# Self-attention loop: when the K/V head-group splits run on the scalar and vector engines, and where the last probability-value product sits among the query-projection matmuls

A Trainium2 kernel in raw Bass, reviewed for correctness before it was run.

## The reference

~~~python
import numpy as np
import jax
import jax.numpy as jnp
def _softmax(x, axis=-1):
    return jax.nn.softmax(x, axis=axis)
def _gelu(x):
    return jax.nn.gelu(x, approximate=True)
def _silu(x):
    return jax.nn.silu(x)
def _sigmoid(x):
    return jax.nn.sigmoid(x)
def _layernorm(x, axis=-1, eps=1e-05):
    m = jnp.mean(x, axis=axis, keepdims=True)
    v = jnp.var(x, axis=axis, keepdims=True)
    return (x - m) / jnp.sqrt(v + eps)
def _scatter_add(tgt, idx, src, axis=0):
    return tgt.at[idx].add(src)
def _segment_sum(src, seg, n):
    return jax.ops.segment_sum(src, seg, n)
kernel_name = 'mk_decoder_preln_d1_seqx_r8_1fa57f'
def setup_inputs(seed: int=0):
    np.random.seed(seed)
    _w = jnp.asarray
    def _rec_inputs():
        import jax
        import jax.numpy as jnp
        _rk = jax.random.key(seed)
        x = 7.22e-05 + 1 * jax.random.normal(jax.random.fold_in(_rk, 1), (8, 128, 512), jnp.float32)
        _lenS = 128 - jax.random.randint(jax.random.fold_in(_rk, 7), (8,), 0, max(1, 128 // 4) + 1, jnp.int32)
        _lenS2 = 128 - jax.random.randint(jax.random.fold_in(_rk, 8), (8,), 0, max(1, 128 // 4) + 1, jnp.int32)
        _ctx_4096P = jax.random.normal(jax.random.fold_in(_rk, 11), (8, 16, 512), jnp.float32)
        _ctx_4096c = jax.random.dirichlet(jax.random.fold_in(_rk, 511), 0.3 * jnp.ones((16,), jnp.float32), (8, 128))
        _ctx_4096t = jnp.einsum('bsk,bkd->bsd', _ctx_4096c, _ctx_4096P)
        _ctx_4096t = _ctx_4096t * jax.lax.rsqrt(jnp.mean(jnp.square(_ctx_4096t)) + 1e-12) * 0.953939
        ctx_4096 = 4.13588e-05 + 0.999923 * (_ctx_4096t + 0.3 * jax.random.normal(jax.random.fold_in(_rk, 611), (8, 128, 512), jnp.float32))
        _validS = jnp.arange(128)[None, :] < _lenS[:, None]
        _validS2 = jnp.arange(128)[None, :] < _lenS2[:, None]
        _causal = jnp.tril(jnp.ones((128, 128), dtype=bool))
        mask_BxSxS2_bk0 = jnp.logical_not(jnp.broadcast_to(_validS2[:, None, :], (8, 128, 128)))
        return (x, ctx_4096, mask_BxSxS2_bk0)
    x, ctx_4096, mask_BxSxS2_bk0 = _rec_inputs()
    def _L0_attn_setup():
        import jax, jax.numpy as jnp
        import numpy as np
        import math
        DIM, NH, NKV, HD = (512, 32, 8, 128)
        BLOCK, NBLK, TOPK = (32, 128, 16)
        def apply_rope(x, cos, sin):
            b, l, h, d = x.shape
            xr = x.reshape(b, l, h, d // 2, 2)
            xe, xo = (xr[..., 0], xr[..., 1])
            c = cos[None, :, None, :]
            s = sin[None, :, None, :]
            oe = xe * c - xo * s
            oo = xe * s + xo * c
            return jnp.stack([oe, oo], axis=-1).reshape(b, l, h, d)
        key = jax.random.key(seed)
        ks = jax.random.split(key, 8)
        x = jax.random.normal(ks[0], (1, 1, DIM), dtype=jnp.float32)
        start_pos = 512
        inv_freq = 1.0 / 500000.0 ** (np.arange(0, HD, 2, dtype=np.float32) / HD)
        ang = np.float32(start_pos) * inv_freq
        freqs_cos = jnp.asarray(np.cos(ang))[None, :]
        freqs_sin = jnp.asarray(np.sin(ang))[None, :]
        sc = 0.02
        wq = jax.random.normal(ks[1], (NH * HD, DIM), dtype=jnp.float32) * sc
        wk = jax.random.normal(ks[2], (NKV * HD, DIM), dtype=jnp.float32) * sc
        wv = jax.random.normal(ks[3], (NKV * HD, DIM), dtype=jnp.float32) * sc
        wo = jax.random.normal(ks[4], (DIM, NH * HD), dtype=jnp.float32) * sc
        k_cache = jax.random.normal(ks[5], (NBLK, BLOCK, NKV, HD), dtype=jnp.float32)
        v_cache = jax.random.normal(ks[6], (NBLK, BLOCK, NKV, HD), dtype=jnp.float32)
        block_idx = jnp.sort(jax.random.randint(ks[7], (TOPK,), 0, NBLK, dtype=jnp.int32))
        return {'x': x, 'freqs_cos': freqs_cos, 'freqs_sin': freqs_sin, 'wq': wq, 'wk': wk, 'wv': wv, 'wo': wo, 'k_cache': k_cache, 'v_cache': v_cache, 'block_idx': block_idx}
    _L0_attn_all = _L0_attn_setup()
    _L0_attn_in = {k: v for k, v in _L0_attn_all.items() if k in ('freqs_cos', 'freqs_sin', 'wq', 'wk', 'wv', 'wo', 'k_cache', 'v_cache', 'block_idx')}
    del _L0_attn_all
    def _L0_xattn_setup():
        import jax, jax.numpy as jnp
        import numpy as np
        B, LQ, LK, D, H, DH = (2, 128, 128, 512, 32, 128)
        EPS = 1e-05
        def _rmsnorm(x, weight):
            var = jnp.mean(jnp.square(x), axis=-1, keepdims=True)
            return x * jax.lax.rsqrt(var + EPS) * weight
        key = jax.random.key(seed)
        ks = jax.random.split(key, 8)
        scale = 0.02
        return {'hidden_states': jax.random.normal(ks[0], (B, LQ, D), jnp.float32), 'key_value_states': jax.random.normal(ks[1], (B, LK, D), jnp.float32), 'attention_mask': jax.random.randint(ks[2], (B, LQ, LK), 0, 2) > 0, 'position_bias': jax.random.normal(ks[3], (H, LQ, LK), jnp.float32), 'ln_weight': jnp.ones((D,), jnp.float32), 'w_q': jax.random.normal(ks[4], (H * DH, D), jnp.float32) * scale, 'w_k': jax.random.normal(ks[5], (H * DH, D), jnp.float32) * scale, 'w_v': jax.random.normal(ks[6], (H * DH, D), jnp.float32) * scale, 'w_out': jax.random.normal(ks[7], (D, H * DH), jnp.float32) * scale}
    _L0_xattn_all = _L0_xattn_setup()
    _L0_xattn_in = {k: v for k, v in _L0_xattn_all.items() if k in ('position_bias', 'ln_weight', 'w_q', 'w_k', 'w_v', 'w_out')}
    del _L0_xattn_all
    def _L0_ffn_setup():
        import jax, jax.numpy as jnp
        import numpy as np
        D_MODEL = 512
        D_FF = 4 * D_MODEL
        B, S = (2, 256)
        key = jax.random.key(seed)
        kx, k1, kb1, k2, kb2 = jax.random.split(key, 5)
        s1 = 1.0 / np.sqrt(D_MODEL)
        s2 = 1.0 / np.sqrt(D_FF)
        return {'x': jax.random.normal(kx, (B, S, D_MODEL), dtype=jnp.float32), 'W1': jax.random.normal(k1, (D_MODEL, D_FF), dtype=jnp.float32) * s1, 'b1': jax.random.normal(kb1, (D_FF,), dtype=jnp.float32) * 0.01, 'W2': jax.random.normal(k2, (D_FF, D_MODEL), dtype=jnp.float32) * s2, 'b2': jax.random.normal(kb2, (D_MODEL,), dtype=jnp.float32) * 0.01}
    _L0_ffn_all = _L0_ffn_setup()
    _L0_ffn_in = {k: v for k, v in _L0_ffn_all.items() if k in ('W1', 'b1', 'W2', 'b2')}
    del _L0_ffn_all
    return {'x': x, 'ctx_4096': ctx_4096, 'mask_BxSxS2_bk0': mask_BxSxS2_bk0, 'L0_attn_freqs_cos': _L0_attn_in['freqs_cos'], 'L0_attn_freqs_sin': _L0_attn_in['freqs_sin'], 'L0_attn_wq': _L0_attn_in['wq'], 'L0_attn_wk': _L0_attn_in['wk'], 'L0_attn_wv': _L0_attn_in['wv'], 'L0_attn_wo': _L0_attn_in['wo'], 'L0_attn_k_cache': _L0_attn_in['k_cache'], 'L0_attn_v_cache': _L0_attn_in['v_cache'], 'L0_attn_block_idx': _L0_attn_in['block_idx'], 'L0_xattn_position_bias': _L0_xattn_in['position_bias'], 'L0_xattn_ln_weight': _L0_xattn_in['ln_weight'], 'L0_xattn_w_q': _L0_xattn_in['w_q'], 'L0_xattn_w_k': _L0_xattn_in['w_k'], 'L0_xattn_w_v': _L0_xattn_in['w_v'], 'L0_xattn_w_out': _L0_xattn_in['w_out'], 'L0_ffn_W1': _L0_ffn_in['W1'], 'L0_ffn_b1': _L0_ffn_in['b1'], 'L0_ffn_W2': _L0_ffn_in['W2'], 'L0_ffn_b2': _L0_ffn_in['b2']}
def reference(x, ctx_4096, mask_BxSxS2_bk0, L0_attn_freqs_cos, L0_attn_freqs_sin, L0_attn_wq, L0_attn_wk, L0_attn_wv, L0_attn_wo, L0_attn_k_cache, L0_attn_v_cache, L0_attn_block_idx, L0_xattn_position_bias, L0_xattn_ln_weight, L0_xattn_w_q, L0_xattn_w_k, L0_xattn_w_v, L0_xattn_w_out, L0_ffn_W1, L0_ffn_b1, L0_ffn_W2, L0_ffn_b2):
    import jax
    import jax.numpy as jnp
    def _L0_attn_ref(x, freqs_cos, freqs_sin, wq, wk, wv, wo, k_cache, v_cache, block_idx):
        import jax, jax.numpy as jnp
        import numpy as np
        import math
        DIM, NH, NKV, HD = (512, 32, 8, 128)
        BLOCK, NBLK, TOPK = (32, 128, 16)
        def apply_rope(x, cos, sin):
            b, l, h, d = x.shape
            xr = x.reshape(b, l, h, d // 2, 2)
            xe, xo = (xr[..., 0], xr[..., 1])
            c = cos[None, :, None, :]
            s = sin[None, :, None, :]
            oe = xe * c - xo * s
            oo = xe * s + xo * c
            return jnp.stack([oe, oo], axis=-1).reshape(b, l, h, d)
        b, l, _ = x.shape
        n_rep = NH // NKV
        q = (x @ wq.T).reshape(b, l, NH, HD)
        k = (x @ wk.T).reshape(b, l, NKV, HD)
        v = (x @ wv.T).reshape(b, l, NKV, HD)
        q = apply_rope(q, freqs_cos, freqs_sin)
        k = apply_rope(k, freqs_cos, freqs_sin)
        k_sel = k_cache[block_idx].reshape(-1, NKV, HD)
        v_sel = v_cache[block_idx].reshape(-1, NKV, HD)
        k_full = jnp.concatenate([k_sel, k[0]], axis=0)
        v_full = jnp.concatenate([v_sel, v[0]], axis=0)
        k_full = jnp.repeat(k_full.transpose(1, 0, 2)[None], n_rep, axis=1)
        v_full = jnp.repeat(v_full.transpose(1, 0, 2)[None], n_rep, axis=1)
        qh = q.transpose(0, 2, 1, 3)
        scores = jnp.einsum('bhld,bhtd->bhlt', qh, k_full) / math.sqrt(HD)
        attn = jax.nn.softmax(scores, axis=-1)
        out = jnp.einsum('bhlt,bhtd->bhld', attn, v_full)
        out = out.transpose(0, 2, 1, 3).reshape(b, l, NH * HD)
        return out @ wo.T
    def _L0_xattn_ref(hidden_states, key_value_states, attention_mask, position_bias, ln_weight, w_q, w_k, w_v, w_out):
        import jax, jax.numpy as jnp
        import numpy as np
        B, LQ, LK, D, H, DH = (2, 128, 128, 512, 32, 128)
        EPS = 1e-05
        def _rmsnorm(x, weight):
            var = jnp.mean(jnp.square(x), axis=-1, keepdims=True)
            return x * jax.lax.rsqrt(var + EPS) * weight
        x = _rmsnorm(hidden_states, ln_weight)
        b, lq, _ = x.shape
        lk = key_value_states.shape[1]
        h_q = (x @ w_q.T).reshape(b, lq, H, DH)
        h_k = (key_value_states @ w_k.T).reshape(b, lk, H, DH)
        h_v = (key_value_states @ w_v.T).reshape(b, lk, H, DH)
        score = jnp.einsum('bqhd,bkhd->bhqk', h_q, h_k)
        score = score + position_bias[None]
        m = attention_mask[:, None]
        score = jnp.where(m, score, -jnp.inf)
        score = jax.nn.softmax(score, axis=-1)
        score = jnp.where(m, score, 0.0)
        attn = jnp.einsum('bhqk,bkhd->bqhd', score, h_v).reshape(b, lq, H * DH)
        out = attn @ w_out.T
        return hidden_states + out
    def _L0_ffn_ref(x, W1, b1, W2, b2):
        import jax, jax.numpy as jnp
        import numpy as np
        D_MODEL = 512
        D_FF = 4 * D_MODEL
        B, S = (2, 256)
        orig_shape = x.shape
        flat_x = x.reshape(-1, D_MODEL)
        h = jax.nn.gelu(flat_x @ W1 + b1)
        y = h @ W2
        y = jnp.nan_to_num(y, nan=0.0, posinf=0.0, neginf=0.0)
        return y.reshape(orig_shape) + b2
    x = x + _L0_attn_ref(_layernorm(x, axis=-1), L0_attn_freqs_cos, L0_attn_freqs_sin, L0_attn_wq, L0_attn_wk, L0_attn_wv, L0_attn_wo, L0_attn_k_cache, L0_attn_v_cache, L0_attn_block_idx)
    x = x + _L0_xattn_ref(_layernorm(x, axis=-1), ctx_4096, mask_BxSxS2_bk0, L0_xattn_position_bias, L0_xattn_ln_weight, L0_xattn_w_q, L0_xattn_w_k, L0_xattn_w_v, L0_xattn_w_out)
    x = x + _L0_ffn_ref(_layernorm(x, axis=-1), L0_ffn_W1, L0_ffn_b1, L0_ffn_W2, L0_ffn_b2)
    return x
_drawn_inputs = setup_inputs
def setup_inputs(seed=0):
    import zlib
    import numpy as np
    out = dict(_drawn_inputs(seed))
    spreads = {'L0_xattn_ln_weight': (1.0, 0.6)}
    factors = {'L0_attn_freqs_cos': 2.672,
     'L0_attn_freqs_sin': 3.798,
     'L0_attn_wk': 8.0,
     'L0_attn_wv': 5.979,
     'L0_ffn_b1': 36.181,
     'L0_ffn_b2': 25.298,
     'L0_attn_k_cache': 8.0,
     'L0_attn_v_cache': 8.0}
    for name, (base, spread) in spreads.items():
        noise = np.random.default_rng([zlib.crc32(name.encode()), seed]).standard_normal(out[name].shape)
        drawn = base * np.exp(spread * noise) if base else spread * noise
        out[name] = jnp.asarray(drawn.astype(out[name].dtype))
    for name, factor in factors.items():
        out[name] = (out[name] * factor).astype(out[name].dtype)
    return out
~~~

## The kernel before

This version passed the check below.

Parts that the change does not touch are left out, as marked.

~~~python
from contextlib import ExitStack
import concourse.bass as bass
from concourse import mybir
F32 = mybir.dt.float32
F32R = mybir.dt.float32r
U8 = mybir.dt.uint8
I32 = mybir.dt.int32
ALU = mybir.AluOpType
ACT = mybir.ActivationFunctionType
AX_X = mybir.AxisListType.X
P = 128
B, D = 8, 512
C = D // P
TOK = B * P
HALF = TOK // 2
NH, NKV = 32, 8
REP = NH // NKV
TOPK, BLOCK, NBLK = 16, 32, 128
T = TOPK * BLOCK + P
KT = T // P
KB = T // BLOCK
TH = T // 2
FF = 4 * D
NF = FF // P
UNITS = 2 * NH
FUNITS = 2 * NF
SCALE = float(P) ** -0.5
EPS = 1e-5
NEG = -1e30
def decoder_layer(nc, x, ctxT, mask, fcos, fsin, wq, wk, wv, wo, kc, vc, bidx,
                  xbias, lnw, xwq, xwk, xwv, xwo, w1, b1, w2, b2, out):
    with ExitStack() as ctx:
        def sb(stack, name, shape, dt=F32):
            return stack.enter_context(nc.sbuf_tensor(name, shape, dt))
        def pair(stack, name, shape):
            return sb(stack, name + "_hi", shape, F32R), sb(stack, name + "_lo", shape, F32R)
        def sem(name):
            return ctx.enter_context(nc.semaphore(name))
# ... lines 39 to 119 left out
        bank = ctx.enter_context(nc.psum_tensor("bank", [P, 8, 512], F32))
# ... lines 121 to 126 left out
        L = {}
# ... lines 128 to 171 left out
        def _(sp):
# ... lines 173 to 215 left out
            for ch in range(C):
# ... lines 217 to 219 left out
                elif ch >= 2:
                    sp.wait_ge(s_clo, ch - 1)
                sp.dma_start(c_raw[:, ch % 2, :], ctxT[:, ch, :]).then_inc(s_ctx[ch % 2], 16)
            sp.wait_ge(a["S"], LAST1)
            sp.dma_start(xwk_raw[:, 0], xwk[0]).then_inc(s_xraw["k"][0], 16)
# ... lines 225 to 297 left out
        def _(pool):
# ... lines 299 to 307 left out
            def rotate(h, hp, loads):
# ... lines 309 to 320 left out
                return last
            def split_wq(h, hp, loads, first=False):
                rotate(None if first else h, hp, loads).then_inc(a_rot1, 1)
                pool.wait_ge(a_rot1, h + 1)
                g.tensor_tensor(wq_rot[:, :, :], wq_cos[:, :, :], wq_sin[:, :, :], ALU.add).then_inc(a["rot"], 1)
                pool.wait_ge(a["wqhi"], h + 1)
                pool.wait_ge(a["rot"], h + 1)
                g.tensor_tensor(wq_lo[:, hp], wq_rot[:, :, :], wq_hi[:, hp], ALU.subtract).then_inc(a["wqlo"], 1)
            def split_lo(dst, raw, hi, hi_sem, h, lo_sem):
                pool.wait_ge(hi_sem, h + 1)
# ... lines 331 to 407 left out
            for b in range(B):
                pool.wait_ge(f["acc"], 4 * FUNITS - (4 if b < 4 else 0) - 3 + b % 4)
                if b == 0:
                    pool.wait_ge(s_xb, B)
                g.tensor_tensor(ysum[:, b, :], yacc[:, b, :], xacc[:, b, :], ALU.add).then_inc(f["sum"], 1)
        @block.scalar
        def _(act):
# ... lines 415 to 417 left out
            def ln_sqrt(p, cnt):
                tiles = slice(4 * ((cnt - 1) // (2 if p == 2 else 1)), 4 * ((cnt - 1) // (2 if p == 2 else 1)) + 4)
                act.wait_ge(L[p, "stat"], cnt)
                s.activation(nrm[:, 1, tiles], nrm[:, 0, tiles], ACT.Sqrt).then_inc(L[p, "sqrt"], 1)
# ... lines 422 to 437 left out
            def kv_evac(m):
                if m < 2:
                    act.wait_ge(s_ktr, m + 1)
                    for g_ in range(4):
                        last = copy(K_all[:, TOPK:KB, 4 * m + g_, :],
                                    bank[:, 6, g_ * P:(g_ + 1) * P].rearrange("p (b t) -> p b t", t=BLOCK))
                else:
                    act.wait_ge(s_kvmm, m + 1)
                    last = copy(V_all[:, KT - 1, (m - 2) * D:(m - 1) * D], bank[:, 4 + m % 2, :])
                last.then_inc(s_kvev, 1)
            def wq_split(h, hp):
                act.wait_ge(a["rot"], h + 1)
                copy(wq_hi[:, hp], wq_rot[:, :, :]).then_inc(a["wqhi"], 1)
            def raw_split(hi, raw, in_sem, loads, out_sem):
                act.wait_ge(in_sem, loads)
                copy(hi, raw).then_inc(out_sem, 1)
            def kv_group(grp, slot):
                act.wait_ge(s_kcache, 16 * TOPK)
                act.wait_ge(s_vcache, 16 * TOPK)
                copy(K_hi[:, slot].rearrange("p (b t) -> p b t", t=BLOCK), K_all[:, :, grp, :]).then_inc(a["Khi"], 1)
                copy(V_hi[:, slot], V_all[:, :, bass.ds(grp * P, P)] if not isinstance(grp, int)
                     else V_all[:, :, grp * P:(grp + 1) * P]).then_inc(a["Vhi"], 1)
            def exps(n, slot, i):
                act.wait_ge(a["max"], 4 * n + i + 1)
                s.activation(prob[:, slot, i, :].rearrange("p (a t) -> p a t", a=2), S_bank[i % 2], ACT.Exp,
                             bias=negmax[:, slot, i:i + 1], scale=1.0,
                             accum_out=rowsum[:, slot, i:i + 1]).then_inc(a["exp"], 1)
            def q_evac(n, k, cnt):
                act.wait_ge(a["q"], cnt)
                copy(q_hi[:, k], M_bank).then_inc(a["qhi"], 1)
            ln_sqrt(1, 1)
            wq_split(0, 0)
# ... lines 470 to 489 left out
            act.wait_ge(s_kvev, 4)
            kv_group(0, 0)
            for i in range(4):
                exps(0, 0, i)
            def a_step(it, u):
                n, k = it * 8 + u, u % 2
                h, hp = it * 4 + u // 2, (u // 2) % 2
                static = isinstance(n, int)
                more1, more2 = (not static or n + 1 < UNITS), (not static or n + 2 < UNITS)
                if not (static and n == 0):
                    act.wait_ge(a["pv"], n)
                    copy(oT_hi[:, :], O_bank).then_inc(a["oThi"], 1)
                for j in range(KT):
                    if j == 0:
                        if more1:
                            exps(n + 1, 1 - k, 0)
                        if more2:
                            act.wait_ge(a["q"], n + 3)
                            copy(q_hi[:, k], M_bank).then_inc(a["qhi"], 1)
                    if static and n == UNITS - 1 and j == 3:
                        raw_split(xwv_hi[:, :, :], xwv_raw[:, :, :], s_xvraw, 16, c["vwhi"])
                        for h_ in range(2):
                            raw_split(xwk_hi[:, h_], xwk_raw[:, h_], s_xraw["k"][h_], 16, c["kwhi"])
                            raw_split(xwq_hi[:, h_], xwq_raw[:, h_], s_xraw["q"][h_], 16, c["qwhi"])
                    act.wait_ge(a["tr"], KT * n + j + 1)
                    copy(pT_hi[:, j, :], T_bank[j % 2 if k == 0 else (j + 1) % 2]).then_inc(a["pThi"], 1)
                    if 0 < j < 4 and more1:
                        exps(n + 1, 1 - k, j)
                if k == 0 and (not static or h + 2 < NH):
                    wq_split(h + 2, hp)
                if k == 1 and (not static or h + 1 < NH):
                    raw_split(wo_hi[:, 1 - hp], wo_raw[:, 1 - hp], s_woraw[1 - hp],
                              (it * 2 + (u // 2 + 1) // 2 + 1) * 16, a["wohi"])
                if u % 4 == 1 and (not static or n // 4 + 1 < UNITS // 4):
                    kv_group(it + (u // 4 + 1) // 2, (u // 4 + 1) % 2)
                if static and UNITS - 6 <= n < UNITS - 2:
                    ch = n - (UNITS - 6)
                    act.wait_ge(s_ctx[ch % 2], 16 * (ch // 2 + 1))
                    copy(cT_hi[:, ch, :], c_raw[:, ch % 2, :]).then_inc(s_chi, 1)
            a_step(0, 0)
            with act.Fori(0, 7) as it:
                for u in range(1, 9):
                    a_step(it, u)
            for u in range(1, 8):
                a_step(7, u)
            act.wait_ge(a["pv"], UNITS)
            copy(oT_hi[:, :], O_bank).then_inc(a["oThi"], 1)
            def k_evac(n, k, cnt):
                act.wait_ge(c["k"], cnt)
                copy(xk[:, k, :, 0, :], XK_bank.rearrange("p (t n) -> p t n", t=4)).then_inc(c["khi"], 1)
            def xq_evac(n, k, cnt):
                act.wait_ge(c["q"], cnt)
                copy(xq_hi[:, k], XQ_bank).then_inc(c["qhi"], 1)
            def c_exps(n, slot):
                for i in range(4):
                    act.wait_ge(c["max"], n + 1)
                    s.activation(xprob[:, slot, i, :], xscore[:, slot, i, :], ACT.Exp,
                                 bias=negmax[:, slot, i:i + 1], scale=1.0,
                                 accum_out=rowsum[:, slot, i:i + 1]).then_inc(c["exp"], 1)
            def residual(half):
                for b in range(4 * half, 4 * half + 4):
# ... lines 551 to 576 left out
            def c_step(it, u):
                n, k = it * 4 + u, u % 2
                h, hp = it * 2 + u // 2, (u // 2) % 2
                static = isinstance(n, int)
                more1, more2 = (not static or n + 1 < UNITS), (not static or n + 2 < UNITS)
                act.wait_ge(c["tr"], n + 1)
                copy(xpT[:, :, 0, :], XT_bank.rearrange("p (t n) -> p t n", t=4)).then_inc(c["pThi"], 1)
# ... lines 584 to 586 left out
                if vs:
                    vhalf = 1 if u % 4 == 0 else 0
                    cnt = (it + u // 4) * 4 + (2 if vhalf else 4)
                    v_evac(vhalf, 0, cnt + 1)
                if more1:
                    c_exps(n + 1, 1 - k)
                if more2:
                    act.wait_ge(c["q"], n + 3)
                    copy(xq_hi[:, k], XQ_bank).then_inc(c["qhi"], 1)
# ... lines 596 to 600 left out
                copy(xoT_hi[:, k].rearrange("p (t n) -> p t n", t=4), xo[:, 1]).then_inc(c["oThi"], 1)
                if more2:
                    k_evac(n + 2, k, n + 3)
                if k == 0 and (not static or h + 2 < NH):
# ... lines 605 to 653 left out
        def _(dve):
# ... lines 655 to 667 left out
            def ln_stats(half):
                for b in range(4 * half, 4 * half + 4):
                    last = v.bn_stats(stats[:, b, :], xacc[:, b, :])
                link(last)
            def layernorm(p, xn, half, meanwhile=None):
                sl = slice(4 * half, 4 * half + 4)
                cnt = (2 if p == 2 else 1) * half
                for b in range(4 * half, 4 * half + 4):
                    last = v.bn_aggr(meanvar[:, b, :], stats[:, b, :])
                link(last)
                v.tensor_scalar(nrm[:, 0, sl], meanvar[:, sl, 1], EPS, None, ALU.add).then_inc(L[p, "stat"], 1)
                if p == 2:
                    for b in range(4 * half, 4 * half + 4):
                        v.scalar_tensor_tensor(xn[:, b, :], xacc[:, b, :], meanvar[:, b, 0:1], lnw_sb[:, :],
                                               ALU.subtract, ALU.mult).then_inc(s_xl, 1)
                if meanwhile:
                    meanwhile()
                newton(p, cnt + 1, sl, 5)
                if p == 2:
                    link(v.tensor_tensor(nrm[:, 6, sl], nrm[:, 5, sl], nrm[:, 5, sl], ALU.mult))
                    link(v.tensor_tensor(nrm[:, 6, sl], nrm[:, 6, sl], meanvar[:, sl, 1], ALU.mult))
                    v.tensor_scalar(nrm[:, 0, sl], nrm[:, 6, sl], EPS, None, ALU.add).then_inc(L[p, "stat"], 1)
                    newton(p, cnt + 2, sl, 7)
                    v.tensor_scalar(nrm[:, 8, sl], nrm[:, 5, sl], 1.0, None, ALU.add)
                    v.scalar_tensor_tensor(nrm[:, 9, sl], meanvar[:, sl, 0], -1.0, nrm[:, 5, sl],
                                           ALU.mult, ALU.mult)
                    v.tensor_tensor(nrm[:, 6, sl], nrm[:, 5, sl], nrm[:, 7, sl], ALU.mult).then_inc(s_factor, 1)
                else:
                    for b in range(4 * half, 4 * half + 4):
                        v.tensor_scalar(xn[:, b, :], xacc[:, b, :], meanvar[:, b, 0:1],
# ... lines 698 to 706 left out
            link(v.tensor_copy(rope[:, 1, 64:P], rope[:, 1, 0:64]))
            link(v.tensor_scalar(rope[:, 1, 0:64], rope[:, 1, 0:64], -1.0, None, ALU.mult))
            v.tensor_scalar(ropeq[:, :, :], rope[:, :, :], SCALE, None, ALU.mult).then_inc(s_rope, 1)
            for half in range(2):
                for b in range(4 * half, 4 * half + 4):
# ... lines 712 to 718 left out
                v.tensor_tensor(kv_stage[m % 2][1][:, :, :], kv_raw[:, m % 2], kv_stage[m % 2][0][:, :, :],
                                ALU.subtract).then_inc(s_kvlo, 1)
            def k_rope(m):
                dve.wait_ge(s_kvmm, m + 1)
                src = bank[:, 4 + m % 2, :].rearrange("p (g e n) -> p g e n", g=4, e=2)
                t_cos = knew[:, 0, :].rearrange("p (g e n) -> p g e n", g=4, e=2)
                t_sin = knew[:, 1, :].rearrange("p (g e n) -> p g e n", g=4, e=2)
                if m:
                    dve.wait_ge(s_ktr, m)
                for e in range(2):
                    cos = rope[:, 0, e * 64:(e + 1) * 64].unsqueeze(1).to_broadcast([P, 4, 64])
                    sin = rope[:, 1, e * 64:(e + 1) * 64].unsqueeze(1).to_broadcast([P, 4, 64])
                    v.tensor_tensor(t_cos[:, :, e, :], src[:, :, e, :], cos, ALU.mult)
                    last = v.tensor_tensor(t_sin[:, :, e, :], src[:, :, 1 - e, :], sin, ALU.mult)
                link(last)
                v.tensor_tensor(knew[:, 2, :], knew[:, 0, :], knew[:, 1, :], ALU.add).then_inc(s_knew, 1)
            def q_lo_evac(k, cnt):
                dve.wait_ge(a["qhi"], cnt)
                v.tensor_tensor(q_lo[:, k], M_bank, q_hi[:, k], ALU.subtract).then_inc(a["qlo"], 1)
            kv_split(0)
            q_lo_evac(0, 1)
            ln_lo(1, 1)
            kv_split(1)
            q_lo_evac(1, 2)
            for m in range(2, 4):
                k_rope(m - 2)
                kv_split(m)
            def kv_group(grp, slot, cnt):
                dve.wait_ge(a["Khi"], cnt)
                v.tensor_tensor(K_lo[:, slot].rearrange("p (b t) -> p b t", t=BLOCK), K_all[:, :, grp, :],
                                K_hi[:, slot].rearrange("p (b t) -> p b t", t=BLOCK),
                                ALU.subtract).then_inc(a["Klo"], 1)
                dve.wait_ge(a["Vhi"], cnt)
                v.tensor_tensor(V_lo[:, slot], V_all[:, :, bass.ds(grp * P, P)] if not isinstance(grp, int)
                                else V_all[:, :, grp * P:(grp + 1) * P],
                                V_hi[:, slot], ALU.subtract).then_inc(a["Vlo"], 1)
            def maxes(n, slot, i):
                dve.wait_ge(a["S"], 4 * n + i + 1)
                v.tensor_reduce(negmax[:, slot, i:i + 1], S_bank[i % 2], mybir.AxisListType.XY, ALU.max,
                                negate=True).then_inc(a["max"], 1)
            def out_lo(n):
                dve.wait_ge(a["oThi"], n)
                v.tensor_tensor(oT_lo[:, :], O_bank, oT_hi[:, :], ALU.subtract).then_inc(a["oTlo"], 1)
            def accumulate(sems, m, k, half, i, M, cnt):
                dve.wait_ge(sems["wo"], 4 * m + i + 1)
                v.scalar_tensor_tensor(xacc[:, 4 * half + i, :], M, rinv[:, k, i:i + 1],
                                       xacc[:, 4 * half + i, :], ALU.mult, ALU.add).then_inc(sems["y"], 1)
            kv_group(0, 0, 1)
            for i in range(4):
                maxes(0, 0, i)
            def a_step(it, u):
                n, k = it * 8 + u, u % 2
                static = isinstance(n, int)
                more1, more2 = (not static or n + 1 < UNITS), (not static or n + 2 < UNITS)
                first = static and n == 0
                for j in range(KT):
                    if j < 4 and more1:
                        maxes(n + 1, 1 - k, j)
                    if j == 0:
                        if not first:
                            out_lo(n)
                        dve.wait_ge(a["exp"], 4 * n + 4)
                        v.reciprocal(rinv[:, k, :], rowsum[:, k, :]).then_inc(a["rinv"], 1)
                        if more2:
                            dve.wait_ge(a["qhi"], n + 3)
                            v.tensor_tensor(q_lo[:, k], M_bank, q_hi[:, k], ALU.subtract).then_inc(a["qlo"], 1)
                    elif not first:
                        if j == 1:
                            dve.wait_ge(a["rinv"], n)
                        accumulate(a, n - 1, 1 - k, 1 - k, j - 1, M_bank, None)
                    dve.wait_ge(a["pThi"], KT * n + j + 1)
                    v.tensor_tensor(pT_lo[:, j, :], T_bank[j % 2 if k == 0 else (j + 1) % 2], pT_hi[:, j, :],
                                    ALU.subtract).then_inc(a["pTlo"], 1)
                if u % 4 == 1 and (not static or n // 4 + 1 < UNITS // 4):
                    kv_group(it + (u // 4 + 1) // 2, (u // 4 + 1) % 2, it * 2 + u // 4 + 2)
            a_step(0, 0)
            with dve.Fori(0, 7) as it:
                for u in range(1, 9):
                    a_step(it, u)
            for u in range(1, 8):
                a_step(7, u)
            out_lo(UNITS)
            dve.wait_ge(a["rinv"], UNITS)
            dve.wait_ge(a["y"], LAST1 - 4)
            ln_stats(0)
            for i in range(4):
                accumulate(a, UNITS - 1, 1, 1, i, bank[:, i, :], None)
            def v_evac(half, j, cnt):
                dve.wait_ge(c["vhi"], cnt)
                v.tensor_tensor(xV_lo[:, half, 2 * j:2 * j + 2, :], XV_bank.rearrange("p (t n) -> p t n", t=2),
                                xV_hi[:, half, 2 * j:2 * j + 2, :], ALU.subtract).then_inc(c["vlo"], 1)
            def xq_lo_evac(k, cnt):
                dve.wait_ge(c["qhi"], cnt)
                v.tensor_tensor(xq_lo[:, k], XQ_bank, xq_hi[:, k], ALU.subtract).then_inc(c["qlo"], 1)
            def xk_lo_evac(k, cnt):
                dve.wait_ge(c["khi"], cnt)
                v.tensor_tensor(xk[:, k, :, 1, :], XK_bank.rearrange("p (t n) -> p t n", t=4), xk[:, k, :, 0, :],
                                ALU.subtract).then_inc(c["klo"], 1)
            dve.wait_ge(s_lnw, 16)
            layernorm(2, xn2, 0, meanwhile=lambda: v_evac(0, 0, 1))
            dve.wait_ge(a["y"], LAST1)
            ln_stats(1)
# ... lines 821 to 823 left out
            v_evac(1, 0, 3)
            layernorm(2, xn2, 1, meanwhile=lambda: xk_lo_evac(1, 2))
            xq_lo_evac(0, 1)
            ln_lo(2, 1)
            def c_score(n, slot, half):
                dve.wait_ge(c["S"], n + 1)
                dve.wait_ge(c["comb"], n + 1)
                v.tensor_tensor(xscore[:, slot], XS_bank[:, :, 0:P], comb[:, half], ALU.add).then_inc(c_s1, 1)
                dve.wait_ge(c_s1, n + 1)
                v.tensor_tensor(xscore[:, slot], XS_bank[:, :, P:2 * P], xscore[:, slot], ALU.add)\
                 .then_inc(c["score"], 1)
                dve.wait_ge(c["score"], n + 1)
                v.tensor_reduce(negmax[:, slot, :], xscore[:, slot], AX_X, ALU.max, negate=True)\
                 .then_inc(c["max"], 1)
            c_score(0, 0, 0)
# ... lines 839 to 842 left out
            def c_step(it, u):
                n, k = it * 4 + u, u % 2
                static = isinstance(n, int)
                more1, more2 = (not static or n + 1 < UNITS), (not static or n + 2 < UNITS)
                first = static and n == 0
                def acc(i):
                    if not first:
                        accumulate(c, n - 1, 1 - k, 1 - k, i, (XW_last if static and not more2 else XW_bank)[i], None)
                dve.wait_ge(c["pThi"], n + 1)
                v.tensor_tensor(xpT[:, :, 1, :], XT_bank.rearrange("p (t n) -> p t n", t=4), xpT[:, :, 0, :],
                                ALU.subtract).then_inc(c["pTlo"], 1)
                if more1:
                    c_score(n + 1, 1 - k, 1 - k)
                vs = (u % 4 == 0 and not first) or (u % 4 == 3 and more1)
                if vs:
                    vhalf = 1 if u % 4 == 0 else 0
                    cnt = (it + u // 4) * 4 + (2 if vhalf else 4)
                    v_evac(vhalf, 0, cnt + 1)
                if not first:
                    dve.wait_ge(c["rinv"], n)
                acc(0)
# ... lines 864 to 866 left out
                v.reciprocal(rinv[:, k, :], rowsum[:, k, :]).then_inc(c_r1, 1)
                if more2:
                    dve.wait_ge(c["qhi"], n + 3)
                    v.tensor_tensor(xq_lo[:, k], XQ_bank, xq_hi[:, k], ALU.subtract).then_inc(c["qlo"], 1)
# ... lines 871 to 882 left out
                v.tensor_tensor(xoT_lo[:, k].rearrange("p (t n) -> p t n", t=4), xo[:, 1],
                                xoT_hi[:, k].rearrange("p (t n) -> p t n", t=4),
                                ALU.subtract).then_inc(c["oTlo"], 1)
                if more2:
                    xk_lo_evac(k, n + 3)
                if more1:
# ... lines 889 to 900 left out
            def last_outputs():
                for i in range(4):
                    accumulate(c, UNITS - 1, 1, 1, i, bank[:, 4 + i, :], None)
            layernorm(3, xn3, 0, meanwhile=last_outputs)
            dve.wait_ge(c["y"], LAST1)
            ln_stats(1)
            layernorm(3, xn3, 1, meanwhile=lambda: ln_lo(3, 0))
            def h_lo(n, k):
                dve.wait_ge(f["hhi"], n + 1)
# ... lines 910 to 929 left out
            for b in range(B):
                if b % 4 == 0:
                    dve.wait_ge(f["acc"], 4 * FUNITS - (4 if b < 4 else 0))
                v.tensor_scalar(finite[:, b, :], yacc[:, b, :], 0.0, 0.0, ALU.mult, ALU.is_equal)\
                 .then_inc(f["finite"], 1)
# ... lines 935 to 939 left out
        def _(pe):
            t = nc.tensor
            def mm3(dst, w, m, start, stop):
                t.matmul(dst, w[0], m[0], start=start, stop=False)
                t.matmul(dst, w[0], m[1], start=False, stop=False)
                return t.matmul(dst, w[1], m[0], start=False, stop=stop)
            def project(dst, w, act_, cols):
                for ch in range(C):
                    last = mm3(dst, [z[:, ch, :] for z in w], [z[:, ch, cols] for z in act_],
                               ch == 0, ch == C - 1)
                return last
            xT = (xT_hi, xT_lo)
            def ln_transpose(p, xn, half):
                for b in range(4 * half, 4 * half + 4):
                    pe.wait_ge(L[p, "xn"], b + 1)
                    if p < 3 and b >= 4:
                        pe.wait_ge(L[p, "lo"], b - 3)
                    for ch in range(C):
                        last = t.transpose(bank[:, ln_bank(p, b), ch * P:(ch + 1) * P], xn[:, b, ch * P:(ch + 1) * P],
                                           ident[:, :])
                    last.then_inc(L[p, "tr"], 1)
            def spin(i, n):
                for _ in range(n):
                    t.matmul(bank[:, i, 0:P], ident[:, :], ident[:, :], start=True, stop=True)
            pe.wait_ge(s_ident, 1)
            spin(7, 44)
            def k_transpose(m):
                pe.wait_ge(s_knew, m + 1)
                if m:
                    pe.wait_ge(s_kvev, m)
                for g_ in range(4):
                    last = t.transpose(bank[:, 6, g_ * P:(g_ + 1) * P], knew[:, 2, g_ * P:(g_ + 1) * P], ident[:, :])
                last.then_inc(s_ktr, 1)
            def queries(m, h, hp, half):
                pe.wait_ge(a["wqlo"], h + 1)
                project(M_bank, [z[:, hp] for z in (wq_hi, wq_lo)], xT,
                        slice(half * HALF, (half + 1) * HALF)).then_inc(a["q"], 1)
            for half in range(2):
                ln_transpose(1, xn1, half)
                if half:
                    spin(6, 18)
                pe.wait_ge(L[1, "lo"], 4 * half + 4)
                if half:
                    pe.wait_ge(a["qlo"], 1)
                queries(half, 0, 0, half)
            for m in range(4):
                pe.wait_ge(s_kvlo, m + 1)
                if m >= 2:
                    pe.wait_ge(s_knew, m - 1)
                for ch in range(C):
                    last = mm3(bank[:, 4 + m % 2, :], [z[:, ch, 0:P] for z in xT],
                               [z[:, ch, :] for z in kv_stage[m % 2]], ch == 0, ch == C - 1)
                last.then_inc(s_kvmm, 1)
                if m >= 1 and m <= 2:
                    k_transpose(m - 1)
            def scores(n, k, ks, i):
                cols = slice(i * P, (i + 1) * P)
                K = (K_hi, K_lo)
                for j, (w, m) in enumerate(((q_hi, 0), (q_hi, 1), (q_lo, 0))):
                    for hf in range(2):
                        last = t.matmul(S_bank[i % 2][:, hf, :], w[:, k, cols], K[m][:, ks, hf * TH:(hf + 1) * TH],
                                        start=(j == 0), stop=(j == 2))
                last.then_inc(a["S"], 1)
            spin(3, 10)
            pe.wait_ge(a["Klo"], 1)
            for i in range(4):
                if i >= 2:
                    pe.wait_ge(a["exp"], i - 1)
                scores(0, 0, 0, i)
            def a_out(m, hp, i, M):
                last = mm3(M, [z[:, i * P:(i + 1) * P] for z in (oT_hi, oT_lo)],
                           [z[:, hp, :] for z in (wo_hi, wo_lo)], True, True)
                last.then_inc(a["wo"], 1)
            def a_step(it, u):
                n, k = it * 8 + u, u % 2
                h = it * 4 + u // 2
                static = isinstance(n, int)
                more1, more2 = (not static or n + 1 < UNITS), (not static or n + 2 < UNITS)
                first = static and n == 0
                ks = (u // 4) % 2
                for j in range(KT):
                    if j < 4 and more1:
                        if j == 0:
                            pe.wait_ge(a["qlo"], n + 2)
                            if u % 4 == 3:
                                pe.wait_ge(a["Klo"], it * 2 + u // 4 + 2)
                        pe.wait_ge(a["exp"], 4 * n + 4 + j - 1)
                        scores(n + 1, 1 - k, ((u + 1) // 4) % 2, j)
                    if j == 0:
                        if not first:
                            pv(n - 1, 1 - k, ((u - 1) // 4) % 2, KT - 1, it, u - 1)
                        if more2:
                            if first:
                                pe.wait_ge(a["qlo"], 2)
                            elif not static or n > 1:
                                pe.wait_ge(a["y"], 4 * n - 4)
                            queries(n + 2, h + 1, ((u + 2) // 2) % 2, k)
                    if j == 0:
                        pe.wait_ge(a["exp"], 4 * n + 4)
                    if not (first and j < 2):
                        pe.wait_ge(a["pTlo"], KT * n + j - 1)
                    for i in range(4):
                        last = t.transpose(T_bank[j % 2 if k == 0 else (j + 1) % 2][:, i * P:(i + 1) * P],
                                           prob[:, k, i, j * P:(j + 1) * P], ident[:, :])
                    last.then_inc(a["tr"], 1)
                    if j and not first:
                        if j == 1:
                            pe.wait_ge(a["oTlo"], n)
                            pe.wait_ge(a["qlo"], min(n + 3, UNITS) if static else n + 3)
                            if k == 1:
                                pe.wait_ge(a["wolo"], h + 1)
                        else:
                            pe.wait_ge(a["y"], 4 * n - 4 + j - 1)
                        a_out(n - 1, ((u - 1) // 2) % 2, j - 1, M_bank)
                    if j:
                        pv(n, k, ks, j - 1, it, u)
            def pv(n, k, ks, j, it, u):
                if j == 0:
                    if not isinstance(n, int) or n:
                        pe.wait_ge(a["oTlo"], n)
                    if u % 4 == 0:
                        pe.wait_ge(a["Vlo"], it * 2 + u // 4 + 1)
                pe.wait_ge(a["pTlo"], KT * n + j + 1)
                last = mm3(O_bank, [z[:, ks, j, :] for z in (V_hi, V_lo)], [z[:, j, :] for z in (pT_hi, pT_lo)],
                           j == 0, j == KT - 1)
                if j == KT - 1:
# ... lines 1066 to 1078 left out
            def values(half, j, cnt):
                if not isinstance(cnt, int) or cnt > 0:
                    pe.wait_ge(c["vlo"], cnt)
                for tt in range(2):
                    tok = (4 * half + 2 * j + tt) * P
                    for ch in range(C):
                        last = mm3(XV_bank[:, tt * 2 * P:(tt + 1) * 2 * P], [z[:, ch, tok:tok + P] for z in cT],
                                   [z[:, ch, :] for z in (xwv_hi, xwv_lo)], ch == 0, ch == C - 1)
                last.then_inc(c["v"], 1)
            def c_queries(h, hp, half):
                pe.wait_ge(c["qwlo"], h + 1)
                project(XQ_bank, [z[:, hp] for z in (xwq_hi, xwq_lo)], xT,
                        slice(half * HALF, (half + 1) * HALF)).then_inc(c["q"], 1)
            def c_keys(h, hp, half):
                pe.wait_ge(c["kwlo"], h + 1)
                project(XK_bank, [z[:, hp] for z in (xwk_hi, xwk_lo)], cT,
                        slice(half * HALF, (half + 1) * HALF)).then_inc(c["k"], 1)
            def c_scores(n, k):
                pe.wait_ge(c["qlo"], n + 1)
                pe.wait_ge(c["klo"], n + 1)
                for i in range(4):
                    cols = slice(i * P, (i + 1) * P)
                    t.matmul(XS_bank[:, i, :], xq_hi[:, k, cols], xk[:, k, i], start=True, stop=False)
                    last = t.matmul(XS_bank[:, i, :], xq_lo[:, k, cols], xk[:, k, i], start=False, stop=True)
                last.then_inc(c["S"], 1)
            spin(5, 12)
# ... lines 1105 to 1122 left out
            def c_out(k, hp, i, M):
                last = mm3(M, [z[:, k, i * P:(i + 1) * P] for z in (xoT_hi, xoT_lo)],
                           [z[:, hp, :] for z in (xwo_hi, xwo_lo)], True, True)
                last.then_inc(c["wo"], 1)
            def c_step(it, u):
                n, k = it * 4 + u, u % 2
                h, hp = it * 2 + u // 2, (u // 2) % 2
                static = isinstance(n, int)
                more1, more2 = (not static or n + 1 < UNITS), (not static or n + 2 < UNITS)
                first = static and n == 0
                def o(i):
                    if not first:
                        if i == 0:
                            pe.wait_ge(c["oTlo"], n)
                            if k == 1:
                                pe.wait_ge(c["owlo"], h + 1)
                        if static and not more2 and i in (1, 2):
                            pe.wait_ge(*((c["klo"], UNITS) if i == 1 else (c["vlo"], 2 * UNITS // 2)))
                        elif i == 3:
                            pe.wait_ge(c["qlo"], min(n + 3, UNITS) if static else n + 3)
                            if static and not more2:
                                pe.wait_ge(c["y"], 4 * n - 4)
                        elif i or not static or n > 1:
                            pe.wait_ge(c["y"], 4 * n - 4 + i if i else 4 * n - 5)
                        c_out(1 - k, ((u - 1) // 2) % 2, i,
                              (XW_last if static and not more2 else XW_bank)[i])
# ... lines 1149 to 1174 left out
                if u % 4 < 2:
                    pe.wait_ge(c["vlo"], (it + u // 4) * 4 + (2 if u % 4 == 0 else 4))
                for i in range(4):
                    t.matmul(XO_bank[:, i, :], xV_hi[:, k, i, hp * P:(hp + 1) * P], xpT[:, i], start=True, stop=False)
# ... lines 1179 to 1202 left out
            def hidden(n, h, hp, k):
                pe.wait_ge(f["w1lo"], h + 1)
                project(H_bank[k], [z[:, hp] for z in (w1_hi, w1_lo)], xT,
                        slice(k * HALF, (k + 1) * HALF)).then_inc(f["h"], 1)
            hidden(0, 0, 0, 0)
            ln_transpose(3, xn3, 1)
# ... lines 1209 to 1264 left out
def kernel(**inputs):
# ... lines 1266 to 1270 left out
    for name, a in layouts({k: np.asarray(v) for k, v in inputs.items()}).items():
        a = np.ascontiguousarray(a)
        arrays[f"in_{name}"] = a
        args.append(nc.dram_tensor(f"in_{name}", a.shape, mybir.dt.from_np(a.dtype), kind="ExternalInput").ap())
    out = nc.dram_tensor("out_x", (B, P, D), F32, kind="ExternalOutput").ap()
# ... lines 1276 to 1279 left out
~~~

## The change

The change takes work off the critical path at unit boundaries of the paged self-attention loop. The scalar engine rounds the next K/V group one unit earlier. The vector engine computes the two residuals separately, K at the second unit of each block of four and V at the fourth, with both together for the last block. On the tensor engine, the last P·V product of the previous unit is issued inside the query projection, after its first contraction chunk, so that projection matmuls cover the wait for the final `pT_lo`.

~~~diff
--- before.py
+++ after.py
@@ -519,9 +519,9 @@
                     wq_split(h + 2, hp)
                 if k == 1 and (not static or h + 1 < NH):
                     raw_split(wo_hi[:, 1 - hp], wo_raw[:, 1 - hp], s_woraw[1 - hp],
                               (it * 2 + (u // 2 + 1) // 2 + 1) * 16, a["wohi"])
-                if u % 4 == 1 and (not static or n // 4 + 1 < UNITS // 4):
+                if u % 4 == 0 and (not static or n // 4 + 1 < UNITS // 4):
                     kv_group(it + (u // 4 + 1) // 2, (u // 4 + 1) % 2)
                 if static and UNITS - 6 <= n < UNITS - 2:
                     ch = n - (UNITS - 6)
                     act.wait_ge(s_ctx[ch % 2], 16 * (ch // 2 + 1))
@@ -742,13 +742,14 @@
             q_lo_evac(1, 2)
             for m in range(2, 4):
                 k_rope(m - 2)
                 kv_split(m)
-            def kv_group(grp, slot, cnt):
+            def k_group(grp, slot, cnt):
                 dve.wait_ge(a["Khi"], cnt)
                 v.tensor_tensor(K_lo[:, slot].rearrange("p (b t) -> p b t", t=BLOCK), K_all[:, :, grp, :],
                                 K_hi[:, slot].rearrange("p (b t) -> p b t", t=BLOCK),
                                 ALU.subtract).then_inc(a["Klo"], 1)
+            def v_group(grp, slot, cnt):
                 dve.wait_ge(a["Vhi"], cnt)
                 v.tensor_tensor(V_lo[:, slot], V_all[:, :, bass.ds(grp * P, P)] if not isinstance(grp, int)
                                 else V_all[:, :, grp * P:(grp + 1) * P],
                                 V_hi[:, slot], ALU.subtract).then_inc(a["Vlo"], 1)
@@ -762,9 +763,10 @@
             def accumulate(sems, m, k, half, i, M, cnt):
                 dve.wait_ge(sems["wo"], 4 * m + i + 1)
                 v.scalar_tensor_tensor(xacc[:, 4 * half + i, :], M, rinv[:, k, i:i + 1],
                                        xacc[:, 4 * half + i, :], ALU.mult, ALU.add).then_inc(sems["y"], 1)
-            kv_group(0, 0, 1)
+            k_group(0, 0, 1)
+            v_group(0, 0, 1)
             for i in range(4):
                 maxes(0, 0, i)
             def a_step(it, u):
                 n, k = it * 8 + u, u % 2
@@ -778,8 +780,15 @@
                         if not first:
                             out_lo(n)
                         dve.wait_ge(a["exp"], 4 * n + 4)
                         v.reciprocal(rinv[:, k, :], rowsum[:, k, :]).then_inc(a["rinv"], 1)
+                        if u % 2 == 1 and (not static or n // 4 + 1 < UNITS // 4):
+                            pair_ = (it + (u // 4 + 1) // 2, (u // 4 + 1) % 2, it * 2 + u // 4 + 2)
+                            last_ = static and n // 4 + 2 == UNITS // 4
+                            if u % 4 == 1:
+                                k_group(*pair_)
+                            if u % 4 == (1 if last_ else 3):
+                                v_group(*pair_)
                         if more2:
                             dve.wait_ge(a["qhi"], n + 3)
                             v.tensor_tensor(q_lo[:, k], M_bank, q_hi[:, k], ALU.subtract).then_inc(a["qlo"], 1)
                     elif not first:
@@ -788,10 +797,8 @@
                         accumulate(a, n - 1, 1 - k, 1 - k, j - 1, M_bank, None)
                     dve.wait_ge(a["pThi"], KT * n + j + 1)
                     v.tensor_tensor(pT_lo[:, j, :], T_bank[j % 2 if k == 0 else (j + 1) % 2], pT_hi[:, j, :],
                                     ALU.subtract).then_inc(a["pTlo"], 1)
-                if u % 4 == 1 and (not static or n // 4 + 1 < UNITS // 4):
-                    kv_group(it + (u // 4 + 1) // 2, (u // 4 + 1) % 2, it * 2 + u // 4 + 2)
             a_step(0, 0)
             with dve.Fori(0, 7) as it:
                 for u in range(1, 9):
                     a_step(it, u)
@@ -969,12 +976,17 @@
                     pe.wait_ge(s_kvev, m)
                 for g_ in range(4):
                     last = t.transpose(bank[:, 6, g_ * P:(g_ + 1) * P], knew[:, 2, g_ * P:(g_ + 1) * P], ident[:, :])
                 last.then_inc(s_ktr, 1)
-            def queries(m, h, hp, half):
+            def queries(m, h, hp, half, meanwhile=None):
                 pe.wait_ge(a["wqlo"], h + 1)
-                project(M_bank, [z[:, hp] for z in (wq_hi, wq_lo)], xT,
-                        slice(half * HALF, (half + 1) * HALF)).then_inc(a["q"], 1)
+                cols = slice(half * HALF, (half + 1) * HALF)
+                for ch in range(C):
+                    last = mm3(M_bank, [z[:, hp, ch, :] for z in (wq_hi, wq_lo)], [z[:, ch, cols] for z in xT],
+                               ch == 0, ch == C - 1)
+                    if ch == 0 and meanwhile:
+                        meanwhile()
+                last.then_inc(a["q"], 1)
             for half in range(2):
                 ln_transpose(1, xn1, half)
                 if half:
                     spin(6, 18)
@@ -1025,16 +1037,18 @@
                                 pe.wait_ge(a["Klo"], it * 2 + u // 4 + 2)
                         pe.wait_ge(a["exp"], 4 * n + 4 + j - 1)
                         scores(n + 1, 1 - k, ((u + 1) // 4) % 2, j)
                     if j == 0:
-                        if not first:
+                        def late_pv():
                             pv(n - 1, 1 - k, ((u - 1) // 4) % 2, KT - 1, it, u - 1)
+                        if not first and not more2:
+                            late_pv()
                         if more2:
                             if first:
                                 pe.wait_ge(a["qlo"], 2)
                             elif not static or n > 1:
                                 pe.wait_ge(a["y"], 4 * n - 4)
-                            queries(n + 2, h + 1, ((u + 2) // 2) % 2, k)
+                            queries(n + 2, h + 1, ((u + 2) // 2) % 2, k, None if first else late_pv)
                     if j == 0:
                         pe.wait_ge(a["exp"], 4 * n + 4)
                     if not (first and j < 2):
                         pe.wait_ge(a["pTlo"], KT * n + j - 1)
~~~

## The check

The check is the build for the chip, then a run in the instruction-level simulator with its race detector on. The run must end, and the outputs must be finite and agree with the reference within bounds. The ways it can end:

A. it passes
B. a data race: two accesses to the same memory (SBUF, PSUM or DRAM) that nothing orders, a PSUM bank conflict among them
C. a semaphore race: a wait that different increments can meet, or an increment or clear that is not ordered with a wait and can change what the wait sees
D. deadlock or hang: instructions wait on each other for ever, whether the build finds the cycle, the simulator stops, or the run times out
E. NaN or inf turns up in an output or on the way
F. wrong values: finite, but they differ from the reference by more than the check allows
G. a read of memory that was never written or still holds another tile's data, or an access out of bounds
H. the build refuses the kernel: no space, an operand or instruction that the hardware rules do not allow, or a check of the builder such as low-precision accumulation
I. the chip stops the program with an error

## The review, before the run

Notation: block m is units 4m to 4m+3 and uses K/V slot m%2. KT = 5, UNITS = 64, so there are 16 blocks.

**Counts.**
- Scalar `kv_group` runs once before the loop, at n=0, and at u=4 and u=8 of seven trips. At n=60, `n // 4 + 1 < 16` is false. Total 16.
- u=4 gives group it+1, slot 0. u=8 gives group it+1, slot 1. The largest group is 7.
- `k_group` runs 1 + 14 (u=1,5) + 1 (n=57) = 16 times.
- `v_group` runs 1 + 14 (u=3,7) + 1 (n=57) = 16 times. At n=59 `last_` is true, so `3 == 1` fails and nothing is doubled.
- At u=1,3 `pair_` is (it, 1, 2it+2). At u=5,7 it is (it+1, 0, 2it+3). Both match the scalar engine's order.

**K_hi/V_hi overwritten (least trusted place).** `kv_group` has no wait of its own against readers. At the end of scalar step 4m it writes slot (m+1)%2, last read by block m-1.
- The last reader is `pv(4m-1, KT-1)`, which the tensor engine now issues even later, inside step 4m.
- Scalar step 4m opens with `act.wait_ge(a["pv"], n)`, n=4m. The value 4m means units 0 to 4m-1 have finished, so the one-step move is just covered.
- `scores(4m-1)` is earlier in tensor order. At n=0 the wait is skipped, but no unit has used slot 1 yet.
- The vector engine's earlier reads of the slot, at steps 4m-7 (K) and 4m-5 (V), are ordered through `Klo`/`Vlo`, the tensor engine and `pv`.

**K_lo/V_lo overwritten.** Both writes follow `out_lo(n)`, which waits for `oThi` ≥ n and hence `pv` ≥ n. At n=4m+1 or 4m+3 this covers unit 4m-1. The n=57 case covers unit 55.

**Consumers.**
- Tensor step 4m+3 waits `Klo` ≥ m+2, produced in vector step 4m+1.
- `pv(4m+4, 0)` waits `Vlo` ≥ m+2, produced in vector step 4m+3, or 57 for block 15.
- `Vlo` ≥ X still implies `Klo` ≥ X, so an unseen wait on `Vlo` keeps its meaning.

**Deadlock from the early vector wait.** `k_group` follows `out_lo(4m+1)`, which needs the scalar copy at the start of step 4m+1. That copy follows `kv_group` in scalar order, so the `Khi` wait adds no edge. `Vhi` is older still.

**Deadlock from the moved product.** `late_pv(n-1)` now sits behind `wqlo` ≥ h+2 and `y` ≥ 4n-4.
- `y` of 4n-4 ends with `accumulate(n-2, 3)` in vector step n-1. It needs `wo` from tensor step n-1 and `pThi` from scalar step n-1, and nothing from step n.
- `wqlo` for head h+1 needs the `wq_split` at the end of scalar step 2h-2, then Pool.
- The scalar engine waits for `pv`, then `q`. The tensor engine increments in that order.
- At n=1 the `y` target is 0. At n=62 and 63 the product keeps its old place.

**PSUM.**
- `late_pv` closes O_bank's accumulation between M_bank's chunk 0 and chunk 1. The Trainium skill's "PSUM — Partial Sum Buffer" page says a starting matmul clears written-bits only in its own 2 KiB bank. Both are full-bank tiles, so neither group disturbs the other.
- M_bank is still guarded by the `y` and `qlo` waits, and O_bank's restart by `oTlo` ≥ n.
- `pT[:, 4]` is rewritten only after unit n's transpose 4, after `late_pv` in tensor order.

**Shapes and numerics.** `z[:, hp, ch, :]` equals the old two-step slice. Chunk order, start/stop flags and arithmetic are the same. `late_pv` is called at once, so its closure holds the right indices.

**Residual doubt.** The elided SP and Pool code may reuse K_all/V_all for context staging. The last splits now end earlier than before, so waits that were sufficient remain so.

Chances: A 90%, B 4%, C 1%, D 2%, E 0.5%, F 1%, G 0.5%, H 1%, I 0%.
Forecast: A

## The result

The version passed the check. It also gave the right result on a Trainium2 chip.

## An earlier try

An earlier version of this change deadlocked:

~~~text
DeadlockException: Deadlock detected!
simulate(): machine quiescent with 35 timeline(s) still parked — deadlock:
  core 0 I-1536: parked on SemWait { wait: SyncWait { sync_type: semaphore, id: 175, ant_name: Some("ctx_in0"), wait_mode: sem_ge_imm, wait_value: Some(16), wait_reg: None }, receive_overhead_ns: 8 }
  core 0 I-1538: parked on DeviceAcquire { device: Engine { engine: Activation, component: WAIT_STAGE }, role: OTHER, parts: DeviceParts { mask: 65535, mode: 0 } }
  core 0 I-1540: parked on DeviceAcquire { device: Engine { engine: Activation, component: WAIT_STAGE }, role: OTHER, parts: DeviceParts { mask: 65535, mode: 0 } }
  core 0 I-1542: parked on DeviceAcquire { device: Engine { engine: Activation, component: WAIT_STAGE }, role: OTHER, parts: DeviceParts { mask: 65535, mode: 0 } }
  core 0 I-1544: parked on DeviceAcquire { device: Engine { engine: Activation, component: WAIT_STAGE }, role: OTHER, parts: DeviceParts { mask: 65535, mode: 0 } }
  core 0 I-1546: parked on DeviceAcquire { device: Engine { engine: Activation, component: WAIT_STAGE }, role: OTHER, parts: DeviceParts { mask: 65535, mode: 0 } }
[cut]
~~~

From that version to this one:

~~~diff
--- before.py
+++ after.py
@@ -776,20 +776,24 @@
                 for j in range(KT):
                     if j < 4 and more1:
                         maxes(n + 1, 1 - k, j)
                     if j == 0:
                         if not first:
                             out_lo(n)
                         dve.wait_ge(a["exp"], 4 * n + 4)
                         v.reciprocal(rinv[:, k, :], rowsum[:, k, :]).then_inc(a["rinv"], 1)
                         if u % 2 == 1 and (not static or n // 4 + 1 < UNITS // 4):
-                            (k_group if u % 4 == 1 else v_group)(it + (u // 4 + 1) // 2, (u // 4 + 1) % 2,
-                                                                 it * 2 + u // 4 + 2)
+                            pair_ = (it + (u // 4 + 1) // 2, (u // 4 + 1) % 2, it * 2 + u // 4 + 2)
+                            last_ = static and n // 4 + 2 == UNITS // 4
+                            if u % 4 == 1:
+                                k_group(*pair_)
+                            if u % 4 == (1 if last_ else 3):
+                                v_group(*pair_)
                         if more2:
                             dve.wait_ge(a["qhi"], n + 3)
                             v.tensor_tensor(q_lo[:, k], M_bank, q_hi[:, k], ALU.subtract).then_inc(a["qlo"], 1)
                     elif not first:
                         if j == 1:
                             dve.wait_ge(a["rinv"], n)
                         accumulate(a, n - 1, 1 - k, 1 - k, j - 1, M_bank, None)
                     dve.wait_ge(a["pThi"], KT * n + j + 1)
                     v.tensor_tensor(pT_lo[:, j, :], T_bank[j % 2 if k == 0 else (j + 1) % 2], pT_hi[:, j, :],
~~~

## Which parts matter

Each of these was run through the same check:

- the change without its part at lines 523 to 523 (from `if u % 4 == 1 and (not static or n // 4 + 1 < UNITS // 4):`) of the kernel before: deadlocked ("DeadlockException: Deadlock detected! / simulate(): machine quiescent with 8 timeline(s) still parked — deadlock: /   core 0 I-1074: parked on DeviceAcquire { device: Engine { engine: Activation, component: WAIT_STAGE }, role: OTHER, parts: DeviceParts { mask: 65535, mode: 0 } }")

## Why

The risky part is ordering between the scalar and vector engines. Two runs bear on it.

**The early vector split of K needs the scalar move.** In step n = 4m+1 the vector engine now runs `k_group` at j = 0. That waits for `a["Khi"]` ≥ m+2, and the `maxes` for j = 1 and the first `pT_lo` come after it.

The scalar engine raises that count in `kv_group`. With `if u % 4 == 0`, `kv_group` sits at the end of scalar step 4m. It precedes the `oThi` copy of step 4m+1, which `out_lo(n)` already needs. The `Khi` wait therefore adds no new dependence.

The run without this part deadlocked, and the code gives the cycle:
- Under the old condition, `kv_group` sits at the end of scalar step 4m+1, after that step's j loop.
- Inside the j loop, at j = 1, the scalar engine issues `exps(n + 1, 1 - k, 1)`. It waits for `max` ≥ 4(n+1)+2.
- The vector engine raises that count in `maxes(n + 1, 1 - k, 1)`, which comes after its `Khi` wait at j = 0.
- So the scalar engine waits for the vector engine, which waits for a later scalar instruction.
- Counting from the start, `Khi` is 1 after `kv_group(0, 0)`, and unit 1 needs 2, so this first closes at unit 1.

The printed part of the message shows only an instruction parked on acquiring the scalar engine's wait stage, which agrees with this cycle but does not name its semaphores.

**The last block needs V early.** The earlier try ran the last `v_group` at n = 59. It deadlocked with a wait on `ctx_in0` for 16.
- At the end of step 58 the scalar engine waits for `s_ctx[0]` ≥ 16, from `UNITS - 6 <= n < UNITS - 2`.
- In the earlier try, the vector engine's last `v_group` came after `out_lo(59)`. That waits for the `oThi` copy at the start of scalar step 59, which follows the parked wait.
- The cycle closes if the first context load waits for the last V split. The line that would show this is left out.

This version sets `last_` at n = 57 and n = 59. V is then split at n = 57. From the scalar engine that step's waits up to the split ask for `oThi` ≥ 57, the `exps` of unit 57 (issued in step 56) and the `kv_group` of step 56. All of these precede the context wait.

**Slot reuse.** The scalar engine overwrites slot (m+1)%2 at the end of step 4m. Block m−1 used that slot last, through unit 4m−1. `act.wait_ge(a["pv"], n)` with n = 4m covers exactly that unit. Moving `kv_group` one more unit earlier would give a wait of 4m−1 and leave the last product unguarded (not run).

**The moved product.** In vector step n−1, the last `accumulate` (which brings `y` to 4n−4) precedes the last `pT_lo` (count 5n). The product already waited for 5n, so the `y` wait now placed ahead of it delays it no further. For h ≥ 1 the `wqlo` wait asks for a Pool split whose scalar copy is issued in scalar step 2h−2, before the scalar engine can wait for this product. The tensor engine still raises `pv` before `q`, the order in which the scalar engine waits.

M_bank's group opens before `late_pv` and closes after it. Each output spans 512 fp32 columns, a full bank, so a start in one should not clear the other's written-bits. Had both shared a bank, a sum could have been overwritten (not run).

**Not settled.** The tensor-engine part was not run without the rest. The bank assignments and the rest of `pv` are left out.

## On a chip

This version also gave the right result on a Trainium2 chip. A simulator pass alone does not show that every relative timing of the engines on silicon gives the same result, and one chip run does not show it either; nothing shown settles that.

## The review in hindsight

The forecast was right. The deciding step was "That copy follows `kv_group` in scalar order, so the `Khi` wait adds no edge." The run that kept the old scalar position deadlocked, so the early K split needs the new position.

The count "`Vlo` ≥ m+2, produced in vector step 4m+3, or 57 for block 15" was right too, but the review did not say why block 15 must differ. The visible condition `UNITS - 6 <= n < UNITS - 2` puts a context wait at the end of scalar step 58. The vector engine cannot pass `out_lo(59)` before that wait ends. The review's "Residual doubt" touched the right area and closed it by noting that the last splits end earlier than before.

One small inaccuracy is "`Vhi` is older still". At n = 57 the V split runs in the same vector step as the K split, and both wait for the `kv_group` of step 56. It does no harm, because that call precedes the `oThi` copy that `out_lo(57)` waits for.

## What to carry to other kernels

When a consumer moves earlier in one engine's program, place its producer in the other engine's order and check that nothing the producer must pass first depends on work behind the consumer's new wait. Of two moves that look like separate tunings, one can need the other: here the run without the scalar part deadlocked. Check the last trips by themselves, because a delay that is harmless in the steady loop can meet a wait belonging to the next phase, as in the earlier try.
